# A change to a kernel

A Trainium2 kernel in raw Bass for eight cores. Each change is traced through the code before it is run; then its result is given, and at the end why.

## The inputs

From the reference program:

~~~python
kernel_name = 'mk_conv_seq_d1_conv_nchw256_8d740e'
_drawn_inputs = setup_inputs
def setup_inputs(seed: int = 0):
    np.random.seed(seed)
    _w = jnp.asarray
    def _rec_inputs():
        import jax
        import jax.numpy as jnp
        _gk = jax.random.key(seed)
        x = -0.0002091 + 1 * jax.random.normal(jax.random.fold_in(_gk, 1), (32, 256, 56, 56), jnp.float32)
        return x
    x = _rec_inputs()
    def _L0_conv_setup():
        import jax, jax.numpy as jnp
        import numpy as np
        B, C, H, W = (32, 256, 56, 56)
        WS = 7
        NH = 4
        DH = 64
        CMID = 256
        EPS = 1e-05
        def _depthwise(x, w):
            return jax.lax.conv_general_dilated(x, w, window_strides=(1, 1), padding='SAME', feature_group_count=x.shape[1], dimension_numbers=('NCHW', 'OIHW', 'NCHW'))
        key = jax.random.key(seed)
        ks = jax.random.split(key, 12)
        return {'x': jax.random.normal(ks[0], (B, C, H, W), jnp.float32), 'bn_gamma': jnp.ones((C,), jnp.float32), 'bn_beta': jnp.zeros((C,), jnp.float32), 'bn_mean': jnp.zeros((C,), jnp.float32), 'bn_var': jnp.ones((C,), jnp.float32), 'w_qk': jax.random.normal(ks[1], (2 * C, C), jnp.float32) * 0.05, 'w_v': jax.random.normal(ks[2], (CMID, C), jnp.float32) * 0.05, 'w_conv3': jax.random.normal(ks[3], (CMID, 1, 3, 3), jnp.float32) * 0.1, 'w_conv5': jax.random.normal(ks[4], (CMID, 1, 5, 5), jnp.float32) * 0.1, 'w_conv7': jax.random.normal(ks[5], (CMID, 1, 7, 7), jnp.float32) * 0.1, 'attn_w': jax.random.uniform(ks[6], (1, CMID, 1, 1), jnp.float32), 'c3_w': jax.random.uniform(ks[7], (1, CMID, 1, 1), jnp.float32), 'c5_w': jax.random.uniform(ks[8], (1, CMID, 1, 1), jnp.float32), 'c7_w': jax.random.uniform(ks[9], (1, CMID, 1, 1), jnp.float32), 'w_proj': jax.random.normal(ks[10], (C, CMID), jnp.float32) * 0.05}
    _L0_conv_all = _L0_conv_setup()
    _L0_conv_in = {k: v for k, v in _L0_conv_all.items() if k in ('bn_gamma', 'bn_beta', 'bn_mean', 'bn_var', 'w_qk', 'w_v', 'w_conv3', 'w_conv5', 'w_conv7', 'attn_w', 'c3_w', 'c5_w', 'c7_w', 'w_proj', )}
    del _L0_conv_all
    return {
        "x": x,
        "L0_conv_bn_gamma": _L0_conv_in["bn_gamma"],
        "L0_conv_bn_beta": _L0_conv_in["bn_beta"],
        "L0_conv_bn_mean": _L0_conv_in["bn_mean"],
        "L0_conv_bn_var": _L0_conv_in["bn_var"],
        "L0_conv_w_qk": _L0_conv_in["w_qk"],
        "L0_conv_w_v": _L0_conv_in["w_v"],
        "L0_conv_w_conv3": _L0_conv_in["w_conv3"],
        "L0_conv_w_conv5": _L0_conv_in["w_conv5"],
        "L0_conv_w_conv7": _L0_conv_in["w_conv7"],
        "L0_conv_attn_w": _L0_conv_in["attn_w"],
        "L0_conv_c3_w": _L0_conv_in["c3_w"],
        "L0_conv_c5_w": _L0_conv_in["c5_w"],
        "L0_conv_c7_w": _L0_conv_in["c7_w"],
        "L0_conv_w_proj": _L0_conv_in["w_proj"],
    }
def setup_inputs(seed=0):
    import zlib
    import numpy as np
    out = dict(_drawn_inputs(seed))
    spreads = {'L0_conv_bn_gamma': (1.0, 0.2),
     'L0_conv_bn_beta': (0.0, 0.1),
     'L0_conv_bn_mean': (0.0, 0.1),
     'L0_conv_bn_var': (1.0, 0.2)}
    factors = {}
    for name, (base, spread) in spreads.items():
        noise = np.random.default_rng([zlib.crc32(name.encode()), seed]).standard_normal(out[name].shape)
        drawn = base * np.exp(spread * noise) if base else spread * noise
        out[name] = jnp.asarray(drawn.astype(out[name].dtype))
    for name, factor in factors.items():
        out[name] = (out[name] * factor).astype(out[name].dtype)
    return out
~~~

## The kernel

This version passes the check below. Parts that the changes do not touch are left out, as marked.

~~~python
from contextlib import ExitStack
import concourse.bass as bass
from concourse import mybir
ALU = mybir.AluOpType
ACT = mybir.ActivationFunctionType
F32 = mybir.dt.float32
F16 = mybir.dt.float16
AX_X = mybir.AxisListType.X
NCORES = 8
P = 128
WS = 7
T = WS * WS
DH = 64
EPS = 1e-5
def window_attention_block(nc, x, w_qk_t, w_v_t, w_proj_t, bn, attn_w, conv7, conv5, conv3, conv_w, out):
    B, C, HW = x.shape
    H = W = 56
    N1, N2 = H // WS, W // WS
    KC = C // P
    ROW = N2 * T
    PAD = ROW + DH - T
    PAIRS = N2 // 2
    CP = P
    T2 = 2 * T
    BANK = 512
    WB = BANK // P
    NW = N1 * N2
    CB = BANK // NW
    CSTEPS = CP // (2 * CB)
    YW = 4
    SCALE = float(DH) ** -0.5
    G2 = 13
    UP = 64.0
# ... lines 34 to 39 stand in the diff
    with ctx:
        def sb(name, shape, dt=F32):
            return ctx.enter_context(nc.sbuf_tensor(name, shape, dt))
        def sem(name):
# ... lines 44 to 65 stand in the diff
        rs = sb("rs", [P, 2, N2])
        wqk = sb("wqk", [P, 2, KC, 2 * C], F16)
        wv = sb("wv", [P, 2, KC, 2, CP], F16)
        wp = sb("wp", [P, 2, 2, C], F16)
        ident = sb("ident", [P, P])
        zero = sb("zero", [P, 1])
        bnp = sb("bnp", [P, 4, KC])
        bna = sb("bna", [P, 5, KC])
        consts = sb("consts", [P, 2, KC])
# ... lines 75 to 84 stand in the diff
        weff_flat = xc_flat[0:T, NS:NS + NF].rearrange("p (u c) -> p u c", u=2)
        weff = xc_flat[0:T, NS:NS + NF].rearrange("p (u o e d) -> p u o e d", u=2, o=KC, e=2)
        stage, used = O[:].rearrange("p e r t -> p (e r t)"), [0]
# ... lines 88 to 90 left out
        NQ, NV = KC * 2 * C, KC * 2 * CP
        w_in = staged(NQ + NV + 2 * C)
# ... lines 93 to 101 left out
        pads_zero = sem("pads_zero")
# ... lines 103 to 112 left out
        taps_zero = sem("taps_cleared")
# ... lines 114 to 117 left out
        taps_hi = sem("taps_hi")
        taps_lo = sem("taps_lo")
# ... lines 120 to 125 left out
        x_loaded = sem("x_loaded")
        stored = sem("stored")
        xf_ready = sem("xf_ready")
        xn_hi = sem("xn_hi")
        xn_lo = sem("xn_lo")
# ... lines 131 to 137 stand in the diff
        s_done = sem("s_done")
        max_ready = sem("max_ready")
        s_read = sem("s_read")
        exp_ready = sem("exp_ready")
        sum_ready = sem("sum_ready")
        rec_ready = sem("rec_ready")
        p_ready = sem("p_ready")
# ... lines 145 to 151 stand in the diff
        conv_read = sem("conv_read")
        conv_read_b = sem("conv_second_read")
        ct_done = sem("ct_done")
# ... lines 155 to 159 left out
        res_done = sem("res_done")
        R1, R2, R4 = N1, 2 * N1, 4 * N1
# ... lines 162 to 170 left out
        PIECES = 8
        def piece(t, c):
            n = HW * KC // PIECES
            kc, at = divmod(c * n, HW)
            return t[:, kc, at:at + n]
        def pixels(t, r):
            v = t.rearrange("p (a i b j) -> p i j a b", a=WS, i=N1, b=WS, j=N2)
# ... lines 178 to 198 stand in the diff
            x0 = (r % N1 * N2 + b * WB) // YW
            return [(vq[:, u, x0 + x],
                     ps[:, VB + b, x * YW * CP:(x + 1) * YW * CP].rearrange("p (y c) -> p c y", y=YW))
                    for x in range(WB // YW)]
        def v_head(u, n, ob):
            x, y = window(n)
            return vq[:, u, x, ob * DH:(ob + 1) * DH, y]
        def pt_source(b):
# ... lines 207 to 223 stand in the diff
        def _(sp):
            def load(n, pieces):
                for c in pieces:
                    sp.dma_start(piece(xb[:, n % 2], c), piece(x_v[n], c)).then_inc(x_loaded, 16)
            def store(n, pieces):
                for c in pieces:
                    sp.dma_start(piece(out_v[n], c), piece(xb[:, n % 2], c)).then_inc(stored, 16)
            sp.dma_start(bnp[:], bn).then_inc(bn_loaded, 16)
            for kc in range(KC):
                sp.dma_start(rows_of(xb[:, 0, kc], 0, 1), rows_of(x_v[0][:, kc], 0, 1)).then_inc(x_first, 16)
            sp.dma_start(w_in[:, 0:NQ], w_qk_t).then_inc(wqk_loaded, 16)
            for dst, src in ((w7, conv7), (w5, conv5), (w3, conv3), (cw[:], conv_w), (aw[:], attn_w)):
                sp.dma_start(dst, src).then_inc(loads, 16)
            sp.dma_start(w_in[:, NQ:NQ + NV], w_v_t).then_inc(wv_loaded, 16)
# ... lines 238 to 272 stand in the diff
                    sp.wait_ge(res_done, B * R2 + 2 * (hi - 1) + kc + 1)
                    sp.dma_start(rows_of(out_v[last][:, kc], lo, hi),
                                 rows_of(xb[:, last % 2, kc], lo, hi)).then_inc(stored, 16)
            sp.wait_ge(stored, (last * PIECES + KC * (len(cuts) - 1)) * 16)
        @block.gpsimd
        def _(pool):
            nc.gpsimd.memset(zero[:], 0.0).then_inc(pads_zero, 1)
            nc.gpsimd.memset(ident[:], 0.0).then_inc(pool_chain, 1)
            nc.gpsimd.memset(ones[:], 1.0).then_inc(pool_chain, 1)
            nc.gpsimd.memset(shift_f32, 0.0).then_inc(pool_chain, 1)
            pool.wait_ge(pool_chain, 3)
            nc.gpsimd.affine_select(out=ident[:], in_=ident[:], compare_op=ALU.not_equal, fill=1.0, base=0,
# ... lines 285 to 291 stand in the diff
                lo, hi = max(0, b_out - R), min(WS, b_out + R + 1)
                mid = shift_f32[:, b_out, R:R + WS, lo:hi]
                m = nc.gpsimd.affine_select(out=mid, in_=mid, compare_op=ALU.not_equal, fill=1.0,
                                            base=-(lo - b_out + R), pattern=[[-WS, WS], [-1, hi - lo]],
# ... lines 296 to 307 stand in the diff
                pool.wait_ge(xn_hi, i * R1 + r)
                nc.gpsimd.tensor_tensor(low, whole, high, ALU.subtract).then_inc(xn_lo, 1)
            def normalise_p(i, r):
                for b in range(2):
                    pool.wait_ge(rec_ready, i * R2 + 2 * r + b + 1)
                    nc.gpsimd.tensor_tensor(Pw[:, b], Pw[:, b], rs[:, b].unsqueeze(2).broadcast_to([P, N2, T]),
                                            ALU.mult).then_inc(p_ready, 1)
            def xc_low(i, r):
                for b in range(2 if r < xc_pool(i) else 1):
                    t = slice(b * WB * T, (b + 1) * WB * T)
                    pool.wait_ge(xc_hi, i * R2 + 2 * r + b + 1)
# ... lines 319 to 325 stand in the diff
                ahead = i + 1 < B
                for r in range(1, N1):
                    normalise_p(i, r)
                    if ahead or r + 2 < N1:
# ... lines 330 to 336 left out
        def _(pe):
# ... lines 338 to 343 left out
            def build_taps(r, g):
                pe.wait_ge(shift_ready, 1)
                pe.wait_ge(weff_lo, 1)
# ... lines 347 to 354 stand in the diff
                        for e in range(2):
                            to = ps[DH * e:DH * e + T, OB + u, (k % WB) * P:(k % WB + 1) * P]
                            m = nc.tensor.matmul(to.rearrange("p (o d) -> p o d", d=DH),
                                                 shift[:, b, WS - 1 - a:2 * WS - 1 - a].rearrange("p a b -> p (a b)"),
                                                 weff[:, u, :, e], start=True, stop=True)
                m.then_inc(taps_done, 1)
            def project_qk(i, r, groups):
                pe.wait_ge(xn_lo, i * R1 + r + 1)
                for g in groups:
                    if r or g >= 2:
                        pe.wait_ge(qk_lo, i * R4 + 4 * r + g - 1)
                    h = QK_ORDER[g]
                    for n, (u, v) in enumerate(PASSES):
                        for kc in range(KC):
                            m = nc.tensor.matmul(tokens(ps[:, QKB + g % 2, 0:ROW]), wqk[:, u, kc, h * P:(h + 1) * P],
                                                 xn[:, v, r % 2, kc, :, 0:T], start=(n == 0 and kc == 0),
# ... lines 371 to 376 stand in the diff
                    pe.wait_ge(v_lo, i * R2 + 2 * (r - 1) + b + 1)
                    if r == 1:
                        pe.wait_ge(res_done, (i + 1) * R2)
                for j in range(b * WB, (b + 1) * WB):
                    for n, (u, v) in enumerate(PASSES):
                        for kc in range(KC):
                            for e in range(2):
                                m = nc.tensor.matmul(ps[DH * e:DH * (e + 1), VB + b, j % WB * CP:(j % WB + 1) * CP],
# ... lines 385 to 416 stand in the diff
                            m = nc.tensor.transpose(ps[:, OB + b, s:s + P],
# ... lines 418 to 433 stand in the diff
                if s == 0 and b == 0:
                    pe.wait_ge(v_lo, (i + 1) * R2)
                before = max((n for n in range(s) if CONVB[n] == first), default=None)
                if before is not None:
                    pe.wait_ge((conv_read, conv_read_b)[b], i * CSTEPS + before + 1)
                elif first == SB:
                    pe.wait_ge(s_read, (i + 1) * R2)
                elif first == QKB and i + 1 < B:
                    pe.wait_ge(qk_lo, (i + 1) * R4 + 4)
                elif first == OB:
                    pe.wait_ge(o_read, (i + 1) * R2)
                for n8 in range(CB):
# ... lines 446 to 454 stand in the diff
                    for b in range(2):
                        convolve_bank(i, s, b)
            def transpose_conv(i, r):
                if r == 0:
                    pe.wait_ge(conv_read, (i + 1) * CSTEPS)
                    pe.wait_ge(conv_read_b, (i + 1) * CSTEPS)
                for j in range(N2):
                    if r >= 2 and j % WB == 0:
# ... lines 463 to 469 stand in the diff
                by_vector = max(r + 1 - xc_pool(i), 0)
                pe.wait_ge(xc_lo, i * (R2 - XC_VECTOR) + 2 * (r + 1) - by_vector)
# ... lines 472 to 475 left out
                for ob in range(KC):
                    if r:
                        pe.wait_ge(res_done, (i + 1) * R2 + 2 * (r - 1) + ob + 1)
                    elif i + 1 < B:
                        pe.wait_ge(v_lo, (i + 1) * R2 + ob + 1)
                    for n, (u, v) in enumerate(PASSES):
                        for e in range(2):
                            m = nc.tensor.matmul(ps[:, VB + ob, 0:ROW], wp[:, u, e, ob * P:(ob + 1) * P],
                                                 xc[:, v, r % 2, e], start=(n == 0 and e == 0),
                                                 stop=(n == NP - 1 and e == 1))
                    m.then_inc(proj_done, 1)
            pe.wait_ge(ident_ready, 1)
# ... lines 488 to 494 stand in the diff
            pe.wait_ge(weights_lo, 1)
            for e in range(2):
                project_v(0, 0, e)
            transpose_weff()
            all_scores(0, 0)
            for g in TAPS_IN_ROW[0]:
                build_taps(0, g)
            for i in range(B):
# ... lines 503 to 547 stand in the diff
        def _(act):
            act.wait_ge(var_ready, 1)
            nc.scalar.activation(bna[:, 1], bna[:, 0], ACT.Sqrt).then_inc(root_ready, 1)
            act.wait_ge(pads_zero, 1)
            nc.scalar.copy(taps_f32[:, DVE_CLEARS:DVE_CLEARS + ACT_CLEARS],
                           zero[:].broadcast_to([P, ACT_CLEARS])).then_inc(taps_zero, 1)
            act.wait_ge(bn_ready, 1)
            def normalise(i, r, halves=range(KC)):
                image = i + r // N1
                if image == 0 and r == 0:
                    act.wait_ge(x_first, 16 * KC)
                elif image == 0 and r == 1:
                    act.wait_ge(x_second, 16 * KC)
                elif image == 0 and r == 4:
# ... lines 562 to 572 stand in the diff
                if r and 0 in groups:
                    act.wait_ge(s_done, i * R2 + 2 * r)
                for g in groups:
                    act.wait_ge(qk_done, i * R4 + 4 * r + g + 1)
                    nc.scalar.mul(*qk_parts(0, g), 1.0 / UP).then_inc(qk_hi, 1)
            def v_high(i, r, banks=range(2)):
                for b in banks:
                    if r == N1 and b == 0:
                        act.wait_ge(ct_done, i * R2 + 2)
                    act.wait_ge(v_done, i * R2 + 2 * r + b + 1)
                    for dst, src in v_parts(0, r, b):
                        m = nc.scalar.mul(dst, src, 1.0 / UP)
                    m.then_inc(v_hi, 1)
            def exponentials(i, r, halves=range(2)):
                for b in halves:
                    act.wait_ge(s_read, i * R2 + 2 * r + b + 1)
                    nc.scalar.activation(Pw[:, b], Pw[:, b], ACT.Exp, scale=SCALE).then_inc(exp_ready, 1)
            def pt_high(i, r, banks):
                for b in banks:
                    act.wait_ge(pt_done, i * R2 + 2 * r + b + 1)
                    nc.scalar.copy(tokens(pt[:, 0, b]), pt_source(b)).then_inc(pt_hi, 1)
            def read_o(i, r):
                act.wait_ge(pv_done, i * R1 + r + 1)
# ... lines 596 to 604 stand in the diff
                act.wait_ge(conv_done, i * C2 + 2 * s + 1)
                nc.scalar.mul(*conv_part(s, 0), 1.0 / (UP * UP_OUT)).then_inc(conv_read, 1)
            def xc_high(i, r):
                if r >= 2:
                    act.wait_ge(proj_done, i * R2 + 2 * (r - 1))
                for b in range(2):
                    act.wait_ge(xcs_ready, i * R2 + 2 * r + b + 1)
                    t = slice(b * WB * T, (b + 1) * WB * T)
                    nc.scalar.copy(xc[:, 0, r % 2, :, t], O[:, :, r, t]).then_inc(xc_hi, 1)
            def read_taps(g):
                act.wait_ge(taps_done, g + 1)
                for u in range(2 - g % 2):
                    for e in range(2):
                        m = nc.scalar.copy(*tap_part(g, u, e))
                    m.then_inc((taps_hi, taps_lo)[u], 1)
            normalise(0, 0)
            act.wait_ge(wqk_loaded, 16)
            for half in range(2):
# ... lines 623 to 629 stand in the diff
            act.wait_ge(loads, 16 * 5)
            nc.scalar.mul(aw[:], aw[:], 1.0 / UP_OUT).then_inc(aw_ready, 1)
            act.wait_ge(wp_loaded, 16)
            nc.scalar.mul(wp[:, 0].rearrange("p e n -> p (e n)"), w_in[:, NQ + NV:], UP_OUT).then_inc(weights_hi, 1)
            for e in range(2):
                v_high(0, 0, (e,))
# ... lines 636 to 642 stand in the diff
            for i in range(B):
# ... lines 644 to 677 stand in the diff
                xc_high(i, 0)
                if ahead:
                    v_high(i, N1, (1,))
# ... lines 681 to 687 left out
        def _(dve):
# ... lines 689 to 712 left out
            def weights_low(n):
                w, cols, up = ((wv, slice(NQ, NQ + NV), UP), (wp, slice(NQ + NV, NQ + NV + 2 * C), UP_OUT))[n]
                dve.wait_ge(weights_hi, n + 1)
# ... lines 716 to 722 stand in the diff
                then(nc.vector.tensor_copy(high0[:, kc], whole[:, kc]))
                m = nc.vector.tensor_tensor(low0[:, kc], whole[:, kc], high0[:, kc], ALU.subtract)
            m.then_inc(xn_lo, 1)
            for half in range(2):
                dve.wait_ge(wqk_hi, half + 1)
                high, w = wqk_half(half, 0)
                low(wqk_half(half, 1)[0], w, UP, high).then_inc(wqk_lo, 1)
            nc.vector.memset(sm[:], 0.0).then_inc(res_done, R2)
            def qk_low(i, r, groups):
                for g in groups:
                    dve.wait_ge(qk_hi, i * R4 + 4 * r + g + 1)
                    low(*qk_parts(1, g), 1.0 / UP, qk_parts(0, g)[0]).then_inc(qk_lo, 1)
            def v_low(i, r, banks=range(2)):
                for b in banks:
                    dve.wait_ge(v_hi, i * R2 + 2 * r + b + 1)
                    for (dst, src), (high, _) in zip(v_parts(1, r, b), v_parts(0, r, b)):
                        m = low(dst, src, 1.0 / UP, high)
                    m.then_inc(v_lo, 1)
# ... lines 741 to 748 left out
            def softmax_sum(i, r, halves=range(2)):
                for b in halves:
                    n = i * R2 + 2 * r + b + 1
                    dve.wait_ge(exp_ready, n)
                    nc.vector.tensor_reduce(sm[:, b], Pw[:, b], AX_X, ALU.add).then_inc(sum_ready, 1)
                    dve.wait_ge(sum_ready, n)
                    nc.vector.reciprocal(rs[:, b], sm[:, b]).then_inc(rec_ready, 1)
# ... lines 756 to 760 left out
            def read_conv(i, s):
                if s == 0:
                    dve.wait_ge(pv_done, (i + 1) * R1)
                dve.wait_ge(conv_done, i * C2 + 2 * s + 2)
                dst, src = conv_part(s, 1)
                nc.vector.tensor_scalar(dst, src, 1.0 / (UP * UP_OUT), None, ALU.mult).then_inc(conv_read_b, 1)
# ... lines 767 to 787 left out
            def read_taps(g):
                if g % 2 == 0:
                    return
                dve.wait_ge(taps_done, g + 1)
                for e in range(2):
                    m = nc.vector.tensor_copy(*tap_part(g, 1, e))
                m.then_inc(taps_lo, 1)
# ... lines 795 to 811 left out
            nc.vector.tensor_copy(shift, shift_f32).then_inc(shift_ready, 1)
            v_low(0, 0)
# ... lines 814 to 820 stand in the diff
                read_taps(g)
            for i in range(B):
# ... lines 823 to 848 stand in the diff
                if ahead:
                    v_low(i, N1, (0,))
# ... lines 851 to 865 left out
def kernel(x, L0_conv_bn_gamma, L0_conv_bn_beta, L0_conv_bn_mean, L0_conv_bn_var, L0_conv_w_qk, L0_conv_w_v,
# ... lines 867 to 872 left out
    B, C, H, W = x.shape
    KC = C // P
# ... lines 875 to 903 left out
~~~

## The check

Each version is built for the chip and then run in the instruction-level simulator with its race detector on. The run must end, and the outputs must be finite and agree with the reference within bounds. A version can fail by a data race, a semaphore race, a deadlock, NaN or inf, wrong values, a read of memory that it has not written, or a refusal by the build. The simulator fills memory that was never written with NaN and refuses most reads of bytes that still belong to an earlier tile.

## Change 1, to the kernel above

~~~diff
--- before.py
+++ after.py
@@ -34,6 +34,8 @@
     UP_OUT = 8.0
     PASSES = ((0, 0), (0, 1), (1, 0))
     NP = len(PASSES)
+    QUARTERS = ((0, 0), (1, 1), (0, 1), (1, 0))
+    UNITS = KC * PAIRS
     TAP_GROUPS = -(-T // WB)
     WARM_UP = 15
     ctx = ExitStack()
@@ -44,22 +46,20 @@
             return ctx.enter_context(nc.semaphore(name))
         ps = ctx.enter_context(nc.psum_tensor("ps", [P, 8, BANK], F32))
         QKB, VB, SB, OB = 0, 2, 4, 6
-        QK_ORDER = (2, 3, 0, 1)
-        CONVB = (SB, VB, QKB, SB, VB, OB, SB, QKB)
+        QK_ORDER = (0, KC, 1, KC + 1)
+        CONVB = (VB, SB, QKB, VB, SB, OB, SB, QKB)
         CTB = (OB, QKB)
         LAST_V = max(n for n, bank in enumerate(CONVB) if bank == VB)
         xb = sb("xb", [P, 2, KC, HW])
-        xf = sb("xf", [P, KC, ROW])
+        xf = sb("xf", [P, 2, KC, ROW])
         xn = sb("xn", [P, 2, 2, KC, N2, DH], F16)
         q = sb("q", [P, 2, KC, PAD], F16)
         k = sb("k", [P, 2, KC, ROW], F16)
-        kd_flat = sb("kd", [P, 2 * KC * 2 * ROW], F16)
         vc = sb("vc", [P, NW * CP])
         O = sb("O", [P, 2, N1, ROW])
         taps = sb("taps", [P, 2 * CP * T2 + P - T2], F16)
         Pn = sb("Pn", [P, PAIRS, KC, 2, DH])
         pt = sb("pt", [P, 2, 2, ROW], F16)
-        PT_flat = sb("PT", [P, 2 * 2 * 2 * ROW], F16)
         xc_flat = sb("xc", [P, 2 * 2 * 2 * ROW], F16)
         mx = sb("mx", [P, 2, N2])
         sm = sb("sm", [P, 2, N2])
@@ -75,10 +75,6 @@
         aw = sb("aw", [P, 2])
         ones = sb("ones", [P, 1])
         cw = sb("cw", [P, 3, KC])
-        kd = kd_flat[:].rearrange("p (u o e w t) -> p u o e w t", u=2, o=KC, e=2, t=T)
-        kd_rows = kd_flat[:].rearrange("p (u o e t) -> p u o e t", u=2, o=KC, e=2)
-        PT = PT_flat[:].rearrange("p (u e r o w q) -> p u e r o w q", u=2, e=2, r=PAIRS, o=KC, w=2)
-        PT_rows = PT_flat[:].rearrange("p (u e b q) -> p u e b q", u=2, e=2, b=2)
         xc = xc_flat[:].rearrange("p (u r e t) -> p u r e t", u=2, r=2, e=2)
         NS, NF = WS * G2 * WS, 2 * C
         shift = xc_flat[0:T, 0:NS].rearrange("p (c a b) -> p c a b", a=G2, b=WS)
@@ -131,7 +127,6 @@
         qk_done = sem("qk_done")
         qk_hi = sem("qk_hi")
         qk_lo = sem("qk_lo")
-        k_spread = sem("k_spread")
         v_done = sem("v_done")
         v_hi = sem("v_hi")
         v_lo = sem("v_lo")
@@ -145,7 +140,6 @@
         pt_done = sem("pt_done")
         pt_hi = sem("pt_hi")
         pt_lo = sem("pt_lo")
-        p_spread = sem("p_spread")
         pv_done = sem("pv_done")
         o_read = sem("o_read")
         conv_done = sem("conv_done")
@@ -178,21 +172,23 @@
             return v[:, r]
         def tokens(t):
             return t.rearrange("p (j t) -> p j t", t=T)
-        Pw = Pn[:, :, :, :, 0:T].rearrange("p (b r) o e k -> p b (r o e) k", b=2)
+        Pw = Pn[:, :, :, :, 0:T].rearrange("p r o e k -> p e (r o) k")
         S = ps[:, SB:SB + 2, 0:ROW].rearrange("p b (g k) -> p b g k", k=T)
-        vq = vc[:].bitcast(F16).rearrange("p (x c u y) -> p u x c y", x=NW // YW, u=2, y=YW)
-        conv = vc[0:T2].rearrange("p (x c y) -> p x c y", x=NW // YW, y=YW)
+        vq = vc[:].bitcast(F16).rearrange("p (u x c y) -> p u x c y", u=2, x=NW // YW, y=YW)
+        conv = vc[0:T2].rearrange("p (h x c y) -> p h x c y", h=2, x=NW // YW, y=YW // 2)
         tap_cols = taps[:, 0:2 * CP * T2].rearrange("p (u c k) -> p u c k", u=2, c=CP)
         taps_f32 = taps[:].bitcast(F32)
         TAP_WORDS = (2 * CP * T2 + P - T2) // 2
         DVE_CLEARS, ACT_CLEARS = TAP_WORDS // 8, TAP_WORDS // 8
+        CLEAR = TAP_WORDS // 16
         def qk_parts(u, g):
             src = ps[:, QKB + g % 2, 0:ROW]
             h = QK_ORDER[g]
             return (q[:, u, h, 0:ROW] if h < KC else k[:, u, h - KC]), src
         def wqk_half(half, u):
-            n = slice((1 - half) * C, (2 - half) * C)
-            return wqk[:, u, :, n], w_in[:, 0:NQ].rearrange("p (k n) -> p k n", k=KC)[:, :, n]
+            def cols(t):
+                return t.rearrange("p (g o c) -> p g o c", o=KC, c=P)[:, :, half]
+            return cols(wqk[:, u].rearrange("p k n -> p (k n)")), cols(w_in[:, 0:NQ])
         def window(n):
             return divmod(n, YW)
         def v_parts(u, r, b):
@@ -207,17 +203,17 @@
             return ps[:, OB + b].rearrange("p (g q) -> p g q", q=DH)[:, :, 0:T]
         def conv_part(s, b):
             cps = slice((2 * s + b) * CB, (2 * s + b + 1) * CB)
-            return conv[:, :, cps], ps[0:T2, CONVB[s] + b].rearrange("p (n x y) -> p x n y", n=CB, y=YW)
+            return conv[:, :, :, cps], ps[0:T2, CONVB[s] + b].rearrange("p (n h x y) -> p h x n y", n=CB, h=2, y=YW // 2)
         def tap_part(g, u, e):
             n = min(WB, T - g * WB)
             return (tap_cols[DH * e:DH * e + T, u, :, T * e + g * WB:T * e + g * WB + n],
                     ps[DH * e:DH * e + T, OB + u, 0:n * P].rearrange("p (k c) -> p c k", k=n))
         TAPS_BY_ROW = (0, 0, 1, 3, 5, 7, 9, 11, TAP_GROUPS)
-        def v_early(i, r):
-            return (range(2) if r == 1 else range(1)) if i == 0 and r < N1 else ()
-        SCORES_BY_ROW = (0, 8, 12)
+        def v_leads(i, r):
+            return i == 0 or r != 1
+        SCORES_BY_ROW = (0, 4, 6)
         SHIFT_ROWS, SUM_ROWS = (2, 3), (5, 6)
-        CONV_BEFORE = 2
+        CONV_BEFORE = 3
         TAPS_IN_ROW = [range(*TAPS_BY_ROW[r:r + 2]) for r in range(N1)]
         block = ctx.enter_context(nc.Block())
         @block.sync
@@ -238,35 +234,18 @@
             for kc in range(KC):
                 sp.dma_start(rows_of(xb[:, 0, kc], 1, 4), rows_of(x_v[0][:, kc], 1, 4)).then_inc(x_second, 16)
             sp.dma_start(w_in[:, NQ + NV:], w_proj_t).then_inc(wp_loaded, 16)
-            def spread_k(i, r):
-                sp.wait_ge(qk_lo, i * R4 + 4 * r + KC)
-                for e in range(2):
-                    p = slice(DH * e, DH * (e + 1))
-                    sp.dma_start(kd_rows[p, :, :, e], k[p]).then_inc(k_spread, 16)
-            def spread_p(i, r):
-                if i == 0 and r == 0:
-                    sp.wait_ge(pads_zero, 6)
-                sp.wait_ge(pt_lo, i * R2 + 2 * (r + 1))
-                for e in range(2):
-                    p = slice(DH * e, DH * (e + 1))
-                    sp.dma_start(PT_rows[p, :, e], pt[p]).then_inc(p_spread, 16)
-            spread_k(0, 0)
             for kc in range(KC):
                 sp.dma_start(rows_of(xb[:, 0, kc], 4, N1), rows_of(x_v[0][:, kc], 4, N1)).then_inc(x_loaded, 16)
-            half = PIECES // 2
             for i in range(B):
-                for r in range(1, N1 + 1):
-                    if r < N1 or i + 1 < B:
-                        spread_k(i, r)
-                    spread_p(i, r - 1)
-                    if i and r <= 2:
-                        if r == 1:
-                            sp.wait_ge(res_done, (i + 1) * R2)
-                        store(i - 1, range((r - 1) * half, r * half))
-                    if i + 1 < B and r in (3, 4):
-                        if r == 3:
-                            sp.wait_ge(stored, i * PIECES * 16)
-                        load(i + 1, range((r - 3) * half, (r - 2) * half))
+                if i:
+                    sp.wait_ge(res_done, (i + 1) * R2)
+                    store(i - 1, range(PIECES))
+                if i + 1 < B:
+                    if i:
+                        sp.wait_ge(stored, i * PIECES * 16)
+                    else:
+                        sp.wait_ge(x_loaded, 16 * KC)
+                    load(i + 1, range(PIECES))
             last, cuts = B - 1, (0, 5, N1)
             for lo, hi in zip(cuts, cuts[1:]):
                 for kc in range(KC):
@@ -285,7 +264,6 @@
                                     pattern=[[-1, P]], channel_multiplier=1).then_inc(ident_ready, 1)
             nc.gpsimd.memset(xn[:].rearrange("p u b k j t -> p (u b k j) t")[:, :, T:], 0.0).then_inc(pads_zero, 1)
             nc.gpsimd.memset(q[:].rearrange("p u o t -> p (u o) t")[:, :, ROW:], 0.0).then_inc(pads_zero, 1)
-            nc.gpsimd.memset(kd_flat[:].bitcast(F32), 0.0).then_inc(pads_zero, 1)
             nc.gpsimd.memset(Pn[:].rearrange("p r o e k -> p (r o e) k")[:, :, T:], 0.0).then_inc(pads_zero, 1)
             R = WS // 2
             for b_out in range(WS):
@@ -296,12 +274,15 @@
                                             channel_multiplier=1)
             m.then_inc(shift_drawn, 1)
             pool.wait_ge(bn_ready, 1)
-            nc.gpsimd.memset(taps_f32[:, DVE_CLEARS + ACT_CLEARS:], 0.0).then_inc(taps_zero, 1)
+            for lo in range(DVE_CLEARS + ACT_CLEARS, TAP_WORDS, CLEAR):
+                m = nc.gpsimd.memset(taps_f32[:, lo:min(lo + CLEAR, TAP_WORDS)], 0.0)
+            m.then_inc(taps_zero, 1)
             def split_xn(i, r):
                 if r >= 2:
                     pool.wait_ge(v_done, i * R2 + 2 * (r - 1))
+                    pool.wait_ge(qk_done, i * R4 + 4 * (r - 1))
                 pool.wait_ge(xf_ready, KC * (i * R1 + r + 1))
-                whole = xf[:].rearrange("p k (j t) -> p k j t", t=T)
+                whole = xf[:, r % 2].rearrange("p k (j t) -> p k j t", t=T)
                 high, low = (xn[:, u, r % 2, :, :, 0:T] for u in range(2))
                 nc.gpsimd.tensor_tensor(high, whole, ones[:].unsqueeze(2).unsqueeze(3).broadcast_to([P, KC, N2, T]),
                                         ALU.mult).then_inc(xn_hi, 1)
@@ -319,7 +300,6 @@
                     nc.gpsimd.tensor_tensor(xc[:, 1, r % 2, :, t], O[:, :, r, t], xc[:, 0, r % 2, :, t],
                                             ALU.subtract).then_inc(xc_lo, 1)
             split_xn(0, 1)
-            nc.gpsimd.memset(PT_flat[:].bitcast(F32), 0.0).then_inc(pads_zero, 1)
             split_xn(0, 2)
             normalise_p(0, 0)
             for i in range(B):
@@ -347,8 +327,8 @@
                 if g:
                     pe.wait_ge(taps_hi, g)
                     pe.wait_ge(taps_lo, g)
-                if r:
-                    pe.wait_ge(pt_lo, 2 * r)
+                if r >= 2:
+                    pe.wait_ge(o_read, 2 * (r - 1))
                 for k in range(g * WB, min(g * WB + WB, T)):
                     a, b = k // WS, k % WS
                     for u in range(2):
@@ -371,6 +351,7 @@
                                                  stop=(n == NP - 1 and kc == KC - 1))
                     m.then_inc(qk_done, 1)
             def project_v(i, r, b):
+                pe.wait_ge(xn_lo, i * R1 + r + 1)
                 if r == N1:
                     pe.wait_ge((conv_read, conv_read_b)[b], i * CSTEPS + LAST_V + 1)
                 elif r:
@@ -385,32 +366,32 @@
                                                      xn[:, u, r % 2, kc, j], wv[:, v, kc, e],
                                                      start=(n == 0 and kc == 0), stop=(n == NP - 1 and kc == KC - 1))
                 m.then_inc(v_done, 1)
-            def scores_start(i, r):
-                pe.wait_ge(qk_lo, i * R4 + 4 * (r + 1))
-                pe.wait_ge(k_spread, (i * R1 + r + 1) * 2 * 16)
             def scores(i, r, g):
-                p, ob, w = g // 4, g // 2 % 2, g % 2
-                t = (2 * p + w) * T
-                b, s = p // 2, (p % 2 * KC + ob) * T2
-                if r and g % N2 == 0:
-                    pe.wait_ge(s_read, i * R2 + 2 * (r - 1) + b + 1)
+                ob, p = divmod(g, PAIRS)
+                pe.wait_ge(qk_lo, i * R4 + 4 * r + 2 * (ob + 1))
+                if r and g == 0:
+                    pe.wait_ge(s_read, i * R2 + 2 * r)
+                s = (p * KC + ob) * T
                 for n, (u, v) in enumerate(PASSES):
-                    m = nc.tensor.matmul(tokens(ps[DH * w:DH * (w + 1), SB + b, s:s + T2]), q[:, u, ob, t:t + DH],
-                                         kd[:, v, ob, :, 2 * p + w], start=(n == 0), stop=(n == NP - 1))
-                if g % N2 == N2 - 1:
-                    m.then_inc(s_done, 1)
+                    for e, w in QUARTERS:
+                        t = (2 * p + w) * T
+                        m = nc.tensor.matmul(ps[DH * w:DH * (w + 1), SB + e, s:s + T],
+                                             q[DH * e:DH * (e + 1), u, ob, t:t + DH],
+                                             k[DH * e:DH * (e + 1), v, ob, t:t + T],
+                                             start=(n == 0), stop=(n == NP - 1))
+                        if g == UNITS - 1 and n == NP - 1 and (e, w) in QUARTERS[2:]:
+                            m.then_inc(s_done, 1)
             def all_scores(i, r):
-                scores_start(i, r)
-                for g in range(2 * N2):
+                for g in range(UNITS):
                     scores(i, r, g)
             def transpose_p(i, r):
                 if r:
                     pe.wait_ge(o_read, i * R2 + 2 * r)
                 if i == 0:
-                    pe.wait_ge(taps_hi, TAPS_BY_ROW[min(r + 1, N1)])
-                    pe.wait_ge(taps_lo, TAPS_BY_ROW[min(r + 1, N1)])
+                    pe.wait_ge(taps_hi, TAPS_BY_ROW[min(r + 2, N1)])
+                    pe.wait_ge(taps_lo, TAPS_BY_ROW[min(r + 2, N1)])
+                pe.wait_ge(p_ready, i * R2 + 2 * (r + 1))
                 for b in range(2):
-                    pe.wait_ge(p_ready, i * R2 + 2 * r + b + 1)
                     for p in range(2 * b, 2 * b + 2):
                         for ob in range(KC):
                             s = ((p % 2) * KC + ob) * P
@@ -418,16 +399,17 @@
                                                     Pn[:, p, ob].rearrange("p e k -> p (e k)"), ident[:])
                     m.then_inc(pt_done, 1)
             def attend(i, r):
-                pe.wait_ge(p_spread, (i * R1 + r + 1) * 2 * 16)
-                if i == 0:
-                    pe.wait_ge(taps_hi, TAPS_BY_ROW[min(r + 2, N1)])
-                    pe.wait_ge(taps_lo, TAPS_BY_ROW[min(r + 2, N1)])
+                pe.wait_ge(pt_lo, i * R2 + 2 * (r + 1))
+                pe.wait_ge(v_lo, i * R2 + 2 * (r + 1))
                 for j in range(N2):
                     for n, (u, v) in enumerate(PASSES):
-                        for ob in range(KC):
-                            to = ps[DH * ob:DH * (ob + 1), OB + j // WB, j % WB * T2:(j % WB + 1) * T2]
-                            m = nc.tensor.matmul(tokens(to), v_head(u, r * N2 + j, ob),
-                                                 PT[:, v, :, j // 2, ob, j % 2], start=(n == 0), stop=(n == NP - 1))
+                        for e, ob in QUARTERS:
+                            rows = slice(DH * e, DH * (e + 1))
+                            at = (j // 2 % 2 * KC + ob) * T2 + j % 2 * T
+                            m = nc.tensor.matmul(ps[DH * ob:DH * (ob + 1), OB + e, j * T:(j + 1) * T],
+                                                 v_head(u, r * N2 + j, ob)[rows],
+                                                 pt[rows, v, j // WB, at:at + T],
+                                                 start=(n == 0), stop=(n == NP - 1))
                 m.then_inc(pv_done, 1)
             def convolve_bank(i, s, b):
                 first = CONVB[s]
@@ -446,9 +428,9 @@
                     cp = (2 * s + b) * CB + n8
                     for n, (u, v) in enumerate(PASSES):
                         at = (u * CP + cp) * T2
-                        to = ps[:, first + b, n8 * NW:(n8 + 1) * NW].rearrange("p (x y) -> p x y", y=YW)
+                        to = ps[:, first + b, n8 * NW:(n8 + 1) * NW].rearrange("p (h x y) -> p x h y", h=2, y=YW // 2)
                         m = nc.tensor.matmul(to, taps[:, at:at + P],
-                                             vq[:, v, :, cp], start=(n == 0), stop=(n == NP - 1))
+                                             vq[:, v, :, cp].rearrange("p x (h y) -> p x h y", h=2), start=(n == 0), stop=(n == NP - 1))
                 m.then_inc(conv_done, 1)
             def convolve(i, steps):
                 for s in steps:
@@ -463,7 +445,7 @@
                         pe.wait_ge(xcs_ready, i * R2 + 2 * (r - 2) + j // WB + 1)
                     x, y = window(r * N2 + j)
                     m = nc.tensor.transpose(ps[:, CTB[r % 2] + j // WB, j % WB * T2:(j % WB + 1) * T2],
-                                            conv[:, x, :, y], ident[0:T2, 0:T2])
+                                            conv[:, y // 2, x, :, y % 2], ident[0:T2, 0:T2])
                     if j % WB == WB - 1:
                         m.then_inc(ct_done, 1)
             def project_out(i, r):
@@ -488,7 +470,7 @@
             pe.wait_ge(bn_ready, 1)
             for _ in range(WARM_UP):
                 nc.tensor.transpose(ps[:, OB, 0:P], ident[:], ident[:])
-            pe.wait_ge(pads_zero, 5)
+            pe.wait_ge(pads_zero, 4)
             for half in range(2):
                 pe.wait_ge(wqk_lo, half + 1)
                 project_qk(0, 0, (2 * half, 2 * half + 1))
@@ -503,45 +485,38 @@
                 ahead = i + 1 < B
                 for r in range(1, N1 + 1):
                     taps_here = TAPS_IN_ROW[r] if i == 0 and r < N1 else ()
-                    early = v_early(i, r)
-                    if r >= 2 and not early:
-                        attend(i, r - 2)
+                    if r < N1 and v_leads(i, r):
+                        project_v(i, r, 0)
+                        for g in taps_here[0:1]:
+                            build_taps(r, g)
+                        project_v(i, r, 1)
+                        for g in taps_here[1:]:
+                            build_taps(r, g)
                     if r < N1 or ahead:
                         project_qk(i, r, (0, 1))
-                    if r >= 2 and early:
-                        attend(i, r - 2)
-                    for e in early:
-                        project_v(i, r, e)
+                    else:
+                        convolve(i, range(CONV_BEFORE))
                     transpose_p(i, r - 1)
-                    if r < N1 and not early:
-                        project_v(i, r, 0)
                     if r < N1 or ahead:
                         project_qk(i, r, (2, 3))
-                    for g in taps_here[0:1]:
-                        build_taps(r, g)
+                    if r < N1 and not v_leads(i, r):
+                        for b in range(2):
+                            project_v(i, r, b)
+                    attend(i, r - 1)
                     if r < N1:
-                        if 1 not in early:
-                            project_v(i, r, 1)
-                        for g in taps_here[1:]:
-                            build_taps(r, g)
                         all_scores(i, r)
-                before = CONV_BEFORE if ahead else CONV_BEFORE + 1
-                convolve(i, range(before))
-                attend(i, N1 - 1)
-                convolve(i, range(before, CSTEPS))
+                convolve(i, range(0 if ahead else CONV_BEFORE, CSTEPS))
                 if ahead:
                     project_v(i, N1, 0)
                 transpose_conv(i, 0)
                 if ahead:
                     project_v(i, N1, 1)
                 transpose_conv(i, 1)
-                if ahead:
-                    scores_start(i, N1)
                 for r in range(N1):
                     if r + 2 < N1:
                         transpose_conv(i, r + 2)
                     if ahead:
-                        for g in range(*(SCORES_BY_ROW + (2 * N2,) * N1)[r:r + 2]):
+                        for g in range(*(SCORES_BY_ROW + (UNITS,) * N1)[r:r + 2]):
                             scores(i, N1, g)
                     project_out(i, r)
         @block.scalar
@@ -562,11 +537,11 @@
                     act.wait_ge(x_loaded, 16 * KC)
                 elif r == N1:
                     act.wait_ge(x_loaded, (KC + image * PIECES) * 16)
-                if r:
-                    act.wait_ge(xn_lo, i * R1 + r)
+                if r >= 2:
+                    act.wait_ge(xn_lo, i * R1 + r - 1)
                 for kc in halves:
                     nc.scalar.activation(
-                        xf[:, kc].rearrange("p (j a b) -> p j a b", a=WS, b=WS),
+                        xf[:, r % 2, kc].rearrange("p (j a b) -> p j a b", a=WS, b=WS),
                         pixels(xb[:, image % 2, kc], r % N1), ACT.Identity,
                         bias=bna[:, 3, kc:kc + 1], scale=bna[:, 2, kc:kc + 1]).then_inc(xf_ready, 1)
             def qk_high(i, r, groups):
@@ -596,9 +571,7 @@
                 if i == 0 and r == 0:
                     act.wait_ge(aw_ready, 1)
                 for e in range(2):
-                    nc.scalar.mul(O[:, e, r].rearrange("p (b j q) -> p b j q", b=2, j=WB),
-                                  ps[:, OB:OB + 2, 0:WB * T2].rearrange("p b (j e q) -> p e b j q", e=2, q=T)[:, e],
-                                  aw[:, e:e + 1]).then_inc(o_read, 1)
+                    nc.scalar.mul(O[:, e, r], ps[:, OB + e, 0:ROW], aw[:, e:e + 1]).then_inc(o_read, 1)
             def read_conv(i, s):
                 if s == 0:
                     act.wait_ge(pv_done, (i + 1) * R1)
@@ -623,7 +596,7 @@
                 nc.scalar.mul(*wqk_half(half, 0), UP).then_inc(wqk_hi, 1)
             act.wait_ge(wv_loaded, 16)
             nc.scalar.mul(wv[:, 0].rearrange("p k e n -> p (k e n)"), w_in[:, NQ:NQ + NV], UP).then_inc(weights_hi, 1)
-            act.wait_ge(pads_zero, 5)
+            act.wait_ge(pads_zero, 4)
             qk_high(0, 0, (0, 1))
             normalise(0, 1)
             qk_high(0, 0, (2, 3))
@@ -636,7 +609,6 @@
             act.wait_ge(weff_t_done, 1)
             nc.scalar.mul(weff_flat[:, 0], ps[0:T, OB, 0:C], UP).then_inc(weff_hi, 1)
             normalise(0, 2)
-            exponentials(0, 0)
             act.wait_ge(taps_zero, 3)
             for g in TAPS_IN_ROW[0]:
                 read_taps(g)
@@ -644,34 +616,29 @@
                 ahead = i + 1 < B
                 for r in range(1, N1 + 1):
                     taps_here = TAPS_IN_ROW[r] if i == 0 and r < N1 else ()
-                    early = v_early(i, r)
-                    if r >= 2 and not early:
-                        read_o(i, r - 2)
+                    if i == 0 or r > 1:
+                        exponentials(i, r - 1, (0,))
+                    if r < N1 and v_leads(i, r):
+                        v_high(i, r, (0,))
+                    if i == 0 or r > 1:
+                        exponentials(i, r - 1, (1,))
+                    if r < N1 and v_leads(i, r):
+                        v_high(i, r, (1,))
+                    for g in taps_here:
+                        read_taps(g)
+                    if r < N1 and (ahead or r + 2 < N1):
+                        normalise(i, r + 2, (0,))
                     if r < N1 or ahead:
                         qk_high(i, r, (0, 1))
-                    if r >= 2 and early:
-                        read_o(i, r - 2)
-                    v_high(i, r, early)
                     pt_high(i, r - 1, (0, 1))
-                    if r < N1 and not early:
-                        v_high(i, r, (0,))
                     if r < N1 or ahead:
                         qk_high(i, r, (2, 3))
-                    for g in taps_here[0:1]:
-                        read_taps(g)
-                    if r < N1:
-                        if 1 not in early:
-                            v_high(i, r, (1,))
-                        for g in taps_here[1:]:
-                            read_taps(g)
-                        for b in range(2):
-                            if ahead or r + 2 < N1:
-                                normalise(i, r + 2, (b,))
-                            exponentials(i, r, (b,))
-                for s in (0, 1):
-                    read_conv(i, s)
-                read_o(i, N1 - 1)
-                for s in range(2, CSTEPS):
+                    if r < N1 and not v_leads(i, r):
+                        v_high(i, r, (0, 1))
+                    read_o(i, r - 1)
+                    if r < N1 and (ahead or r + 2 < N1):
+                        normalise(i, r + 2, (1,))
+                for s in range(CSTEPS):
                     read_conv(i, s)
                 if ahead:
                     v_high(i, N1, (0,))
@@ -716,7 +683,7 @@
                 names = "abc"[:len(w.shape) - 2]
                 flat = f"p {' '.join(names)} -> p ({' '.join(names)})"
                 low(w[:, 1].rearrange(flat), w_in[:, cols], up, w[:, 0].rearrange(flat)).then_inc(weights_lo, 1)
-            whole = xf[:].rearrange("p k (j t) -> p k j t", t=T)
+            whole = xf[:, 0].rearrange("p k (j t) -> p k j t", t=T)
             high0, low0 = (xn[:, u, 0, :, :, 0:T] for u in range(2))
             for kc in range(KC):
                 dve.wait_ge(xf_ready, kc + 1)
@@ -814,7 +781,6 @@
             dve.wait_ge(weff_hi, 1)
             low(weff_flat[:, 1], ps[0:T, OB, 0:C], UP, weff_flat[:, 0]).then_inc(weff_lo, 1)
             softmax_shift(0, 0)
-            softmax_sum(0, 0)
             weights_low(1)
             dve.wait_ge(taps_zero, 3)
             for g in TAPS_IN_ROW[0]:
@@ -823,26 +789,21 @@
                 ahead = i + 1 < B
                 for r in range(1, N1 + 1):
                     taps_here = TAPS_IN_ROW[r] if i == 0 and r < N1 else ()
+                    if i == 0 or r > 1:
+                        softmax_sum(i, r - 1)
+                    if r < N1 and v_leads(i, r):
+                        v_low(i, r)
+                    for g in taps_here:
+                        read_taps(g)
                     if r < N1 or ahead:
                         qk_low(i, r, (0, 1))
-                    early = v_early(i, r)
                     pt_low(i, r - 1, (0, 1))
-                    if r < N1 and not early:
-                        v_low(i, r, (0,))
                     if r < N1 or ahead:
-                        qk_low(i, r, (2,))
-                    for g in taps_here[0:1]:
-                        read_taps(g)
-                    if r < N1 or ahead:
-                        qk_low(i, r, (3,))
-                    if early:
-                        v_low(i, r, (0,))
+                        qk_low(i, r, (2, 3))
+                    if r < N1 and not v_leads(i, r):
+                        v_low(i, r)
                     if r < N1:
-                        for g in taps_here[1:]:
-                            read_taps(g)
                         softmax_shift(i, r)
-                        softmax_sum(i, r)
-                        v_low(i, r, (1,))
                 for s in range(CSTEPS):
                     read_conv(i, s)
                 combine(i, 0)
~~~

### Trace

1. Hunks in order.
 - Constants `QUARTERS`, `UNITS = 8`.
 - `QK_ORDER` becomes (0,2,1,3), `CONVB` becomes (VB,SB,QKB,VB,SB,OB,SB,QKB), and `xf` gets two slots.
 - `kd`, `PT`, `k_spread` and `p_spread` go.
 - Views `Pw`, `vq`, `conv` and `wqk_half` change; `conv_part` gains a dimension.
 - `v_leads`, `SCORES_BY_ROW = (0,4,6)`, `CONV_BEFORE = 3`.
 - SP loads and stores whole images.
 - Pool has fewer `pads_zero`, a chunked tap clear, and a `qk_done` wait.
 - PE: `build_taps` waits `o_read`; `scores` and `attend` become 64-row matmuls; the loop is reordered.
 - ACT: the `normalise` wait, `read_o` and the loop change. DVE: the loop changes.

2. Weights. `cols` splits 1024 columns as g=4, o=2, c=128. Half 0 holds q0 and k0 for both kc. `QK_ORDER` groups (0,1) are h=0 and h=2, the columns [0,128) and [256,384), exactly half 0. `wqk_lo >= half+1` covers them.

3. Scores layout. Output goes to `ps[DH*w.., SB+e, s:s+T]` with s=(p*2+ob)*49, last 343..392. `S` reads bank e, group (p,ob); `Pw` is `p e (r o) k`, the same order. The q slice ends at 343+64=407=PAD, and q columns 392..406 are zeroed under `pads_zero`. All 64 rows of each half are written, so no NaN row exists.

4. Do the interleaved groups clear each other's bits? The Trainium skill (PSUM) says `first_mm` clears one bank times the written quadrants. The four (e,w) pairs are four distinct bank-halves, and each completes before the next unit starts there. Row tile e always writes bank SB+e, so different row tiles do not share a bank. `attend` does the same with OB+e and half ob.

5. `s_done`. At g=7, n=2, it is raised by (0,1) and then (1,0). Bank SB is complete after (0,1), since (0,0) was issued earlier; SB+1 is complete after (1,0), since (1,1) preceded it. The Trainium skill (TensorE) states that matmuls complete in program order. Two increments per row match R2.

6. P and V. A transpose puts (e,k) on partitions and (p%2,ob,w,q) on columns. `at = (j//2%2*KC+ob)*T2 + j%2*T` picks that, with bank `j//WB`. For j=5, p=2, the slot is 1 and at=ob*98+49, correct. Keys 49..63 are zeros from the `Pn` pad. Output `j*T` in OB+e is what `read_o` takes as `O[:, e, r]`.
 Can `pt_high(r-1)` overwrite `pt` while `attend(r-2)` reads it? ACT ran `read_o(i,r-2)` in the preceding trip, which waits `pv_done`. `pt_low` follows `pt_hi`. This closes.

7. `vc` aliasing. For V, the f32 word is u*4096+x*256+2c+y//2. For conv it is h*4096+x*256+2c+(y%2). Channel c overlays only channel c, and `read_conv` writes a bank's channels after its `conv_done`; s=0 also waits `pv_done`. The PSUM order `(n h x y)` is the same in the matmul target and `conv_part`, and `transpose_conv` reads `conv[:, y//2, x, :, y%2]`. Next-image V for b=0 covers x=0 in both halves, windows 0..3, guarded by `ct_done` i*R2+2.
 `conv_part` has four free dimensions. Is that legal? h and x merge (4096=16*256; 32=16*2), and n and y merge on the destination, so at most three remain on the source. The Trainium skill gives a 4-D operand layout, so it fits.

8. `pads_zero`. The remaining increments are zero, xn, q, Pn: 4. PE and ACT wait 4. `taps_zero`: TAP_WORDS=12559, Pool chunks start at 3138 with step 784, 13 chunks, and only the last raises 1. Each Q7 core performs its chunks in turn, and the last instruction completes when all cores finish. Total 3 with ACT and DVE.

9. `xf` and `xn`. `normalise(0,1)` no longer waits `xn_lo`. Could Pool's increment precede DVE's row 0 increment? ACT first does `qk_high(0,0,(0,1))`, needing `qk_done`, and `project_qk` waited `xn_lo >= 1`. It is ordered. `normalise(0,2)` reuses slot 0 and waits 1; row 3 waits 2, so row 1 is split. `split_xn(r)` reuses the xn slot after `v_done` 2(r-1) and `qk_done` 4(r-1), which cover row r-2. At row 8, N1 is even, so parity continues.

10. Cycle test, image 0, trip 1. DVE `softmax_sum(0,0)` needs ACT exponentials, whose shift ran before the loop. PE projects V(1) after `v_lo` 1 and 2, and builds tap 0. ACT reads it after both `v_high`. DVE then does `qk_low`, `pt_low`; Pool `normalise_p(0,0)` has its sums. Trip 3: `project_v(0,3)` needs `xn_lo` 4, from Pool after `normalise_p(0,1)`, whose sum is in DVE trip 2. Two-tap trips: the second tap waits for the first to be read, after V(r,1), which PE already issued. Trip 8 needs split row 8, behind `normalise_p(6)`, summed in trip 7. No cycle.

11. Taps in OB. `build_taps` at r=2 waits `o_read` 2, meaning row 0 was read. At r=1 `weff_lo` covers OB. `transpose_p(r-1)` waits TAPS_BY_ROW[r+1], all taps built in trip r. At r=8 the `min` caps it at 13. `read_o(0,0)` overwrites staging in O only after `pt_lo`, which follows `weights_low(1)` on DVE.

12. Convolution banks. s=0 VB waits `v_lo` (i+1)*R2; s=1 SB waits `s_read`; s=2 QKB on the last image has no wait, but PE's scores for row 7 waited `qk_lo` for all four groups. s=5 OB waits `o_read`. On the last image steps 0..2 fill three bank pairs without needing any read; step 3 waits after `attend`. LAST_V=3 matches the last VB step.

13. SP, B=4. Image 1 loads after x_loaded 32, so ACT's waits of 32 cannot be met by its pieces. For i=1, `res_done` 32 implies ACT passed the wait for 160, then stores, then stored 128, then load(2) into slot 0. Final stored: 3*8+4=28 pieces, as waited.

14. Tail scores. Both `s_done` now arrive in PE row 2, where previously bank 0's came in row 0, while `SHIFT_ROWS` begins at 2. Before them PE needs `xcs_ready` through row 2 and `res_done` of row 0. The DVE tail loop is left out, so its placement cannot be checked fully; the printed PE order, with transposes two rows ahead, is consistent with a shift at row 2. SB itself is free, as `transpose_conv(i,0)` waited all `conv_read`.

15. Weighing. No printed line yields a fault. The riskiest new access is the direct read of `pt` by 64-row matmuls, closed by `pt_lo` before and `pv_done` in `read_o` after. The residual risk is the unseen DVE tail against the later `s_done`. The forecast is a pass.

Verdict before the run: it passes the check (chance of passing: 80 in 100).

### Result

The version passed the check. It also gave the right result on a Trainium2 chip.

## Why change 1 passed

A near version failed with a data race:

~~~text
RaceCondition: Single-core race (core 0)
READ(xn) without proper synchronization with prior op WRITE(xn) which is Pool instruction #34, but this READ is only synchronized with Pool instructions through #20.
Prior Instruction I-178 :  PL TensorTensor wait:S[xf_ready]>=4 out=[dt.float16@xn_set+1024:[[4096, 128], [64, 16], [1, 49]]] in=[dt.float32@xf_set+784:[[1568, 128], [1, 784]], dt.float32@ones_set:[[1, 128], [0, 2], [0, 8], [0, 49]]] op=AluOpType.mult  update:S[xn_hi]++1
[cut]
~~~

From that version to this one:

~~~diff
--- before.py
+++ after.py
@@ -244,4 +244,6 @@
                     if i:
                         sp.wait_ge(stored, i * PIECES * 16)
+                    else:
+                        sp.wait_ge(x_loaded, 16 * KC)
                     load(i + 1, range(PIECES))
             last, cuts = B - 1, (0, 5, N1)
@@ -350,4 +352,5 @@
                     m.then_inc(qk_done, 1)
             def project_v(i, r, b):
+                pe.wait_ge(xn_lo, i * R1 + r + 1)
                 if r == N1:
                     pe.wait_ge((conv_read, conv_read_b)[b], i * CSTEPS + LAST_V + 1)
~~~

The riskiest place is the V projection, now issued before Q/K. For image 0, `v_leads(i, r)` is true at every row, so trip 1 on PE runs `project_v(i, r, 0)` before `project_qk(i, r, (0, 1))`. In the kernel before the change, `project_qk` always came first, and its `pe.wait_ge(xn_lo, i * R1 + r + 1)` protected the `xn` reads of `project_v` as well. With the order swapped, `project_v` needs its own wait, and the passing version has exactly that line. For row 1 it waits for `xn_lo` 2. Pool raises that after the subtraction, which itself follows `pool.wait_ge(xn_hi, ...)`, so both halves of the row are covered.

The near version lacks the line. It also lacks `sp.wait_ge(x_loaded, 16 * KC)`, but that line orders loads into `xb`; the message is about `xn`. The message names the Pool TensorTensor that waits `xf_ready`>=4 and writes `xn_set+1024`. That is KC*(0+1+1)=4, so image 0, row 1, slot 1, high half: the first multiply of `split_xn(0, 1)`. The printed part of the message does not name the reader. In the printed code, `project_qk` and Pool's own subtraction wait before they read slot 1, so the unprotected read is that of `project_v(0, 1, 0)`, which is the first to come on PE. The deciding rule comes from the code and the message: a read of what another engine wrote needs a wait that covers its producer, and a wait placed later on the reader's engine does not cover it.

The trace in hindsight. The forecast was right, but the place that broke nearby was not closed. Step 1 omits the wait added to `project_v`. Step 9 checks when `xn` may be rewritten, not whether V reads it after the write. Step 10 says "`project_v(0,3)` needs `xn_lo` 4", which is the right line and count, but uses it only to rule out a cycle. Step 15 picks `pt` as the riskiest access. Step 14 rests on the left-out DVE tail; the pass settles that doubt for the simulator run, and the chip gave the right result too.

To carry over. When a change moves one consumer ahead of another on the same engine, check whether the moved one relied on the other's wait. Give it a wait on the producer's count for that row.
